# A change to a kernel

A Trainium2 kernel in raw Bass. Each change is traced through the code before it is run; then its result is given, and at the end why.

## The inputs

From the reference program:

~~~python
kernel_name = 'mk_gnn_preln_d4_gnn_r8_c96fd2'
~~~

The reference program's inputs, by name, type and shape:

~~~text
x: float32 [12500, 96]
src: int32 [200000]
dst: int32 [200000]
edge_attr_96: float32 [200000, 96]
L0_gnn_W0: float32 [2, 96, 96]
L0_gnn_b0: float32 [2, 96]
L0_gnn_W1: float32 [2, 96, 96]
L0_gnn_b1: float32 [2, 96]
L0_gnn_W2: float32 [2, 192, 96]
L0_gnn_b2: float32 [2, 96]
L1_gnn_W: float32 [96, 96]
L1_gnn_b: float32 [96]
L2_gnn_W1: float32 [96, 96]
L2_gnn_b1: float32 [96]
L2_gnn_W2: float32 [96, 96]
L2_gnn_b2: float32 [96]
L2_gnn_W3: float32 [96, 96]
L2_gnn_b3: float32 [96]
L3_gnn_Wm1: float32 [192, 96]
L3_gnn_bm1: float32 [96]
L3_gnn_Wm2: float32 [96, 96]
L3_gnn_bm2: float32 [96]
L3_gnn_Wu1: float32 [192, 96]
L3_gnn_bu1: float32 [96]
L3_gnn_Wu2: float32 [96, 96]
L3_gnn_bu2: float32 [96]
~~~

## The kernel

This version passes the check below. Parts that the changes do not touch are left out, as marked.

~~~python
from contextlib import ExitStack
import concourse.bass as bass
from concourse import mybir
F32 = mybir.dt.float32
I32 = mybir.dt.int32
I16 = mybir.dt.int16
F16 = mybir.dt.float16
BF16 = mybir.dt.bfloat16
FP8 = mybir.dt.float8e4
U8 = mybir.dt.uint8
ALU = mybir.AluOpType
ACT = mybir.ActivationFunctionType
AX = mybir.AxisListType.X
N, D = 12500, 96
E = 200000
NT = 98
NPAD = NT * 128
P = 128
TPG = 8
GE = P * TPG
GROUPS = -(-E // GE)
LAST = E - GE
MASKED = (GROUPS * GE - E) // TPG
TAIL = (GROUPS - 1) * GE
TAIL_TILES, TAIL_ROWS = -(-(E - TAIL) // P), (E - TAIL) % P
SHORT = 16 * (TPG - TAIL_TILES)
TAIL_WHOLE = TAIL + (E - TAIL) // P * P
WIN = 128
EXTRA = (N - 1) // WIN
SPLIT = 55
DB = 57
DG = 113
HEAD, SKIP = DB - SPLIT, DG - 108
GG = GROUPS - DG
DT = DG * TPG
TURNS, SLOTS, SIDE = 11, 8, 5
AC = 7
# ... lines 38 to 40 left out
FAR = -1.0e6
# ... lines 42 to 55 left out
CLEAR_AT = (0, 6400, 7957, 9514, 11071, N + WIN)
CONSTANTS = 8 + len(CLEAR_AT) - 1
PREPARE_AT = {32 * c - 22: c for c in range(1, BATCHES)}
SETUP_FD = 8
SETUP_ROWS = SETUP_FD + 7
SETUP_T = SETUP_ROWS + 2 + BATCHES + 2
# ... lines 62 to 75 stand in the diff
LISTS_AT = {1 + 3 * n: n for n in range(12)}
TURN_BATCH_AT = {32 * c - 21 + (FIRST_GROUP_QUAD - 32 * c + 24) % 5 + 5 * n: (c, n) for c in range(1, BATCHES) for n in range(2)}
LEAD = 5
PW, PQ = 3 * D + 2, 3 * D
TURN_AT = 3
HALVES, UNITS = 2, 2 * TURNS
UNIT_AT = 4
# ... lines 83 to 101 stand in the diff
       "clr": (0, 1, 1, 0, 0, 0, 1), "xc": (1, 1, 2, 1, 0, 0, 1), "sq": (1, 1, 2, 1, 0, 0, 1),
       "var": (1, 1, 2, 1, 0, 0, 1), "sd": (1, 1, 2, 1, 0, 0, 1), "read": (0, 1, 1, 1, 1, 1, 1),
       "chain": (3, 3, 7, 5, 1, 1, 6), "h": (1,) * 7, "hi": (1,) * 7, "r1": (1,) * 7, "mid": (1,) * 7, "lo": (1,) * 7, "tab": (1,) * 7, "par": (0, 1, 1, 1, 1, 1, 0),
       "tr": (0, 0, 0, 1, 1, 1, 1), "ev": (0, 0, 0, 1, 1, 1, 1), "pq": (0,) * 6 + (1,), "pqc": (0,) * 6 + (1,),
       "xl": (0, 0, 1, 1, 0, 0, 1), "res": (0, 0, 1, 1, 0, 0, 1), "ht": (0,) * 6 + (1,), "q": (0,) * 6 + (1,)}
def build(nc, t, out):
    ctx = ExitStack()
    with ctx:
        def sb(name, shape, dt=F32):
            return ctx.enter_context(nc.sbuf_tensor(name, shape, dt))
# ... lines 112 to 121 left out
        newparts = [nc.dram_tensor(f"newparts{k}", (P, NT * PQ), BF16, kind="Internal").ap() for k in range(2)]
        part_rows = [parts.rearrange("p (j q) -> (p j) q", q=PQ) for parts in newparts]
# ... lines 124 to 130 left out
        REL = sb("REL", [P, (GROUPS + 1) * TPG])
# ... lines 132 to 147 left out
        GP = [place.bitcast(BF16).rearrange("p (i q) -> p i q", i=TPG) for place in (
# ... lines 149 to 154 left out
        BLK = [work[:, k:k + (NT + 1) * WIN // 4].bitcast(FP8) for k in (2048, 8232)]
        OH = [work[:, k * TPG * WIN:(k + 1) * TPG * WIN].rearrange("p (i w) -> p i w", i=TPG) for k in range(2)]
        OHB = [work[:, k * TPG * WIN // 2:(k + 1) * TPG * WIN // 2].bitcast(BF16).rearrange("p (i w) -> p i w", i=TPG)
# ... lines 158 to 181 left out
        PCOL = sb("PCOL", [P, 1])
        START = sb("START", [P, GROUPS])
# ... lines 184 to 187 left out
        XI = sb("XI", [1, 3 * P], I32)
# ... lines 189 to 223 left out
        BASE_I, LAST_I = rowi[:, :], work[0:1, 7456:7456 + GROUPS].bitcast(I32)
        C_ROW, CX_ROW, BASE_F, NE_ROW = (rowf[:, k * GROUPS:(k + 1) * GROUPS] for k in range(4))
# ... lines 226 to 230 left out
        w_m1 = wt(8, D, 2)
        w_m2 = wt(10)
        w_u1 = [wt(11, D), wt(12, D)]
# ... lines 234 to 239 stand in the diff
        s_x = sem("s_x")
        s_w = sem("s_w")
        s_const = sem("s_const")
# ... lines 243 to 248 left out
        R = {name: sem(f"r_{name}") for name in PER if PER[name][1]}
# ... lines 250 to 255 left out
        p_ld = [sem(f"p_ld{m}") for m in range(AC)]
# ... lines 257 to 274 left out
        e_rows = [sem(f"e_rows{k}") for k in range(PLACE)]
        f_oh, f_sum, f_acc = (sem(n) for n in ("f_oh", "f_sum", "f_acc"))
        f_cp, f_turn = sem("f_cp"), sem("f_turn")
        g_cp, g_turn, s_parts = sem("g_cp"), sem("g_turn"), sem("s_parts")
        s_src = sem("s_src")
        f_rows = [sem(f"f_rows{k}") for k in range(PLACE)]
# ... lines 281 to 286 left out
        d_mm = sem("d_mm")
        d_cp = sem("d_cp")
        d_turn = sem("d_turn")
        d_add = sem("d_add")
# ... lines 291 to 295 left out
        TURN_B, PRE_B, OUT_B = (4, 3), ((5, 6), (2, 3)), (1, 7)
        EWIN = PS[0:D, OUT_B[0], 4 * D:4 * D + WIN]
        PLACES = PS[:, 7, 4 * D:4 * D + WIN]
# ... lines 299 to 307 left out
        def at(s, name, phase):
            return 0 if s is R else UNITS * sum(PER[name][:phase])
# ... lines 310 to 319 left out
        def tiles(half, u):
            if half == 0:
                return u * 5, 5, u * 2
# ... lines 323 to 333 stand in the diff
            return 4 if not isinstance(f, int) or f < FOURS else NT % 4
        def u3(ap, n):
            return ap[:, 0:n * D].rearrange("p (j f) -> p j f", f=D)
        def apart(phase, half, u):
            return phase > 0 and half == 1 and isinstance(u, int) and u == TURNS - 1
        def beside_last(half, u):
            return half == 1 and isinstance(u, int) and u == TURNS - 2
        def stat(s, name, phase, half, u, part):
            if isinstance(u, int) and u == TURNS - 1 and PER[name][phase] == 2:
# ... lines 343 to 365 left out
        def load(eng, etype, ap, hi):
            return nc.values_load(ap, engines=[etype], min_val=0, max_val=hi,
                                  skip_runtime_bounds_check_because=NONE)
        block = ctx.enter_context(nc.Block())
        ET = mybir.EngineType
        @block.sync
        def _(sp):
# ... lines 373 to 375 left out
            sp.dma_start(BASE_I[:, 0:GROUPS - 1], d2[:, :, 0], allow_slow_non_contiguous=True).then_inc(s_rows, 16)
            sp.dma_start(LAST_I[:, 0:GROUPS - 1], d2[:, :, GE - 1], allow_slow_non_contiguous=True).then_inc(s_rows, 16)
            first = (GROUPS - 1) * GE
# ... lines 379 to 412 left out
            for k, name in enumerate(("L2_gnn_b1", "L2_gnn_b2", "L2_gnn_b3")):
                sp.dma_start(b_l2[k], row(t[name]).to_broadcast([P, D])).then_inc(s_w, 16)
            for name, dst in (("dst", REL[:, :].bitcast(I32)), ("src", SRC[:, :])):
# ... lines 416 to 427 left out
                sp.dma_start(tail[:, TAIL_TILES:TPG],
                             t[name][0:P * (TPG - TAIL_TILES)].rearrange("(p i) -> p i", p=P)).then_inc(s_edges, 16)
            def load_pieces(d, b0, m, n):
                sp.wait_ge(d_mm, d * AC + (b0 * AC + m + n))
                sp.nop(nofuse=True)
                sp.dma_start(AB_BYTES[:, m * ACW:(m + n) * ACW], amat_rows[bass.ds(d * P, P), m * ACW:(m + n) * ACW]
                             ).then_inc(d_ld[m], 16)
            def load_block(d, b0):
                for m, n in LOADS:
                    load_pieces(d, b0, m, n)
            def load_parts(a, pieces):
                for m in pieces:
                    w = NT // AC * PQ
                    sp.dma_start(PARTS[:, m * w:(m + 1) * w], newparts[a % 2][:, m * w:(m + 1) * w]).then_inc(p_ld[m], 16)
            def new_parts(a):
                with sp.If(fast > 0):
                    for k in range(2):
# ... lines 445 to 456 stand in the diff
                    load_parts(a, (3, 6))
                with sp.Else():
# ... lines 459 to 462 left out
                    load_parts(a, range(AC))
            sp.wait_ge(s_ready, 1)
            n_extra = load(sp, ET.SP, NX[0:1, 0:1], EXTRA)
# ... lines 466 to 476 left out
            fast = load(sp, ET.SP, FAST[0:1, 0:1], 1)
            new_parts(1)
            with sp.If(fast > 0):
                sp.wait_ge(f_acc, 2 + GG)
                sp.wait_ge(d_add, 1 + DB)
# ... lines 482 to 488 left out
                         ).then_inc(s_deg, 16)
            for a in range(1, 6):
# ... lines 491 to 498 stand in the diff
            def attributes(row):
                return t["edge_attr_96"][bass.ds(row, GE), :].rearrange("(p i) f -> p (i f)", i=TPG)
            def table_window(g, k, reused=True):
                if reused:
                    sp.wait_ge(e_pre, g * 2 - 6)
                base = load(sp, ET.SP, BASE_I[0:1, bass.ds(g, 1)], N - 1)
                sp.dma_start(QW[:, k, :], qtable[bass.ds(base, WIN), :]).then_inc(e_q[k], 16)
            def edge_loads(g, row, k):
                sp.wait_ge(e_sum, g + 1)
                if isinstance(g, int) and g == GROUPS - 1:
                    whole, rest = t["edge_attr_96"][TAIL:TAIL_WHOLE, :], t["edge_attr_96"][TAIL_WHOLE:E, :]
                    sp.dma_start(ATTR[k % 2][:, 0:(TAIL_TILES - 1) * D].rearrange("p (i f) -> p i f", f=D),
                                 whole.rearrange("(i p) f -> p i f", p=P)).then_inc(e_attr[k % 2], 16)
                    sp.dma_start(ATTR[k % 2][0:TAIL_ROWS, (TAIL_TILES - 1) * D:TAIL_TILES * D], rest
# ... lines 513 to 526 left out
            def turned_rows(f):
                n = fours(f)
                sp.dma_start(HT[:, 0:n * P], hturned[:, bass.ds(f * (4 * P), n * P)]).then_inc(z_ht, 16)
                sp.dma_start(XF[:, 0:n * D], xres[:, bass.ds(f * (4 * D), n * D)]).then_inc(z_xl, 16)
# ... lines 531 to 569 left out
            with sp.Else():
                edge_network(False)
                with sp.If(n_extra > 0):
                    sp.wait_ge(e_acc, 2 + GROUPS)
                    with sp.Fori(0, EXTRA) as j:
                        sp.wait_ge(x_acc, j + (6 * EXTRA + 1))
                        base = load(sp, ET.SP, XI[0:1, bass.ds(j + P, 1)], N - 1)
                        row = load(sp, ET.SP, XI[0:1, bass.ds(j + 2 * P, 1)], LAST)
                        sp.dma_start(ATTR[0], attributes(row)).then_inc(x_ld, 16)
                        sp.dma_start(QW[:, 0, :], qtable[bass.ds(base, WIN), :]).then_inc(x_ld, 16)
# ... lines 580 to 586 left out
            sp.dma_start(out[N - N % P:N, :], HF[0:N % P, D:2 * D]).then_inc(z_st, 16)
            sp.wait_ge(z_st, 16 * (FOURS + 3))
        @block.gpsimd
        def _(pool):
            pool.memset(QW[:, :, :], 0.0).then_inc(s_const, 1)
            pool.memset(ones[:, :], 1.0).then_inc(s_const, 1)
            pool.iota(IOI[:, 0:MW], pattern=[[1, MW]], base=0, channel_multiplier=0).then_inc(s_const, 1)
            pool.iota(IOI[:, MW:MW + 1], pattern=[[1, 1]], base=0, channel_multiplier=1).then_inc(s_const, 1)
# ... lines 595 to 598 left out
            pool.affine_select(out=ident[:, :], in_=ident[:, :], compare_op=ALU.not_equal, fill=1.0,
                               base=0, pattern=[[-1, P]], channel_multiplier=1).then_inc(s_const, 1)
# ... lines 601 to 615 left out
            def gather(a, k, i, landed):
                pool.indirect_dma_start(G[:, k, i, 0:D], None, table_rows[a % 2],
                                        bass.IndirectOffsetOnAxis(ap=IDX[:, k, i:i + 1], axis=0)).then_inc(landed, 16)
            def group(a, k, when, idx, landed):
                pool.wait_ge(idx, when)
                pool.nop(nofuse=True)
                for i in range(TPG):
                    gather(a, k, i, landed)
            def extras(a):
                with pool.If(n_extra > 0):
                    with pool.Fori(0, EXTRA) as j:
                        group(a, 0, j + (a * EXTRA + 1), x_idx, x_rows[a // 4])
            def first_tile(g, i):
# ... lines 629 to 648 stand in the diff
                window_rows(1)
                pool.wait_ge(s_parts, 16 * UNITS)
                pool.wait_ge(s_src, 7)
                c = 2
                for g in range(GG):
# ... lines 654 to 656 left out
                    for i in range(tiles_of(g, GG)):
                        rows_of(0, g, i)
            def all_groups(a):
                with pool.Fori(0, GROUPS // 2) as i:
# ... lines 661 to 663 left out
            def aggregation(a):
# ... lines 665 to 667 left out
                with pool.If(fast > 0):
                    if a == 1:
                        for k in range(2):
# ... lines 671 to 678 stand in the diff
                    pool.nop(nofuse=True)
                    all_groups(a)
            def edge_network():
                pool.wait_ge(S["tab"], 16 * done(S, "tab", 6))
                pool.nop(nofuse=True)
                for g in range(GROUPS):
                    if g >= PLACE:
                        pool.wait_ge(e_pre, 2 * (g - PLACE + 1))
                    for n in range(tiles_of(g, GROUPS)):
                        gather_tile(6, g % PLACE, g * TPG + n, n, e_rows[g % PLACE])
# ... lines 689 to 692 left out
            with pool.If(fast == 0):
                pool.wait_ge(f_sum, 2 + GG)
# ... lines 695 to 703 left out
        def _(act):
            def load_in(v):
# ... lines 706 to 710 left out
                if whole_tiles < n:
                    act.dma_start(XIN[v % 4][0:N % P, whole_tiles * D:(whole_tiles + 1) * D],
                                 t["x"][N - N % P:N, :]).then_inc(n_xt, 16)
# ... lines 714 to 765 left out
            def store_rows(s, phase, half, u):
# ... lines 767 to 772 left out
                act.dma_start(tables[phase % 2][:, bass.ds(t0 * D, n * D)], h[:, 0:n * D]).then_inc(s["tab"], 16)
                if PHASES[phase] in ("l0b", "l1", "l2c"):
                    act.dma_start(xres[:, bass.ds(t0 * D, n * D)], xl[:, 0:n * D]).then_inc(s["res"], 16)
# ... lines 776 to 805 left out
            def evict(phase, half, u):
# ... lines 807 to 822 left out
                if PHASES[phase] == "l2c":
                    act.wait_ge(S["ev"], this(S, "ev", phase, v))
                    act.dma_start(hturned[:, bass.ds(t0 * P, n * P)], hts[0:D, 0:n * P]).then_inc(S["ht"], 16)
            def load_x(phase, half, u, first=False):
# ... lines 827 to 833 left out
                if PHASES[phase] != "l0b":
                    act.dma_start(xl[:, 0:n * D], xres[:, bass.ds(t0 * D, n * D)]).then_inc(loaded, 16)
# ... lines 836 to 839 left out
                if cut:
                    act.dma_start(xl[0:N % P, 2 * D:3 * D], src[N - N % P:N, :]).then_inc(n_xt, 16)
# ... lines 842 to 941 left out
            def place_quad(q):
# ... lines 943 to 947 left out
                if q % QUADS == 0 and b >= 2:
                    act.wait_ge(d_mm, AC * b)
                    act.wait_ge(a_st[b % 2], 16 * (b // 2))
                    act.wait_ge(b_chk, 2 * b - 3)
                blocks = BLK[(b + 1) % 2].rearrange("p (j k) -> p j k", k=WIN)
# ... lines 953 to 958 left out
            def first_pass():
                at_r = {0: (0, stage_clear), 1: (0, copy_turned_parts), 4: (0, square), 6: (0, root),
                        8: (0, rows_and_first), 10: (0, second_part), 12: (0, store_parts)}
                for q in range(DB * QUADS):
# ... lines 963 to 966 left out
                    for half, r0 in enumerate((6, 22)):
                        if r == r0 and half == 0:
                            act.wait_ge(d_add, 1 + HEAD + SIDE * i)
                        if r == r0 and half == 1:
                            act.wait_ge(f_acc, 2 + SLOTS * i + UNIT_AT - SKIP)
                        if r - r0 in at_r:
                            at_r[r - r0][1](S, 1, half, i - 1)
                act.wait_ge(d_add, 1 + DB)
                act.wait_ge(f_acc, 2 + GG)
# ... lines 976 to 983 left out
            def nodes(s, phase):
                with act.Fori(0, TURNS - 1) as u:
                    for half in range(HALVES):
                        unit(s, phase, half, u)
                last_x(phase)
                last_units(s, phase)
# ... lines 990 to 1004 stand in the diff
                act.activation(DINV[:, :], DEG[:, :], ACT.Sqrt).then_inc(s_rt, 1)
            def index(g, k, when, used, done, first=0):
                act.wait_ge(used, when)
                act.nop(nofuse=True)
                act.activation(IDX[:, k, :], SRC[:, bass.ds(g * TPG + first * TPG, TPG)], ACT.Copy).then_inc(done, 1)
            def indices(a):
                with act.Fori(0, GROUPS // 2) as i:
                    for k in range(2):
                        index(i * 2 + k, k, i * 2 + (a * GROUPS + k + 1), a_sum, a_idx)
            def copy_turned(when, turned, done):
                act.wait_ge(turned, when)
# ... lines 1016 to 1046 left out
            def extras(a):
                with act.If(n_extra > 0):
# ... lines 1049 to 1052 left out
                    with act.Fori(0, EXTRA) as j:
# ... lines 1054 to 1056 left out
                        act.activation(IDX[:, 0, :], SRC[:, bass.ds(g * TPG, TPG)], ACT.Copy).then_inc(x_idx, 1)
# ... lines 1058 to 1070 left out
            with act.If(fast == 0):
                act.wait_ge(f_sum, 2 + GG)
# ... lines 1073 to 1080 left out
            for a in range(1, 6):
                if a == 1:
                    for k in range(2):
                        act.wait_ge(a_st[k], 16 * ((DB + 1 - k) // 2))
# ... lines 1085 to 1108 left out
        def _(dve):
# ... lines 1110 to 1119 left out
            def link(ins):
                steps[0] += 1
                ins.then_inc(s_dv, 1)
                dve.wait_ge(s_dv, steps[0])
            stt = dve.scalar_tensor_tensor
            top, none, ok, mdeg = (okrow[:, k:k + 1] for k in range(4))
# ... lines 1126 to 1198 left out
            def weights():
                dve.wait_ge(s_pe, 4)
                link(dve.tensor_copy(WTR[0:D, :, 0:D + 1], PS[0:D, 3, 0:4 * P].rearrange("f (c k) -> f c k", c=4)[:, :, 0:D + 1]))
                assert steps[0] == SETUP_TURNED
# ... lines 1203 to 1209 left out
                link(dve.memset(MRING[:, :, MW:MW + 1], 1.0))
            def guards():
                link(dve.tensor_scalar(top, BASE_F[:, DG:DG + 1], float(DB * WIN), None, ALU.is_lt))
# ... lines 1213 to 1220 stand in the diff
                link(dve.tensor_reduce(on_time, NE_ROW[:, 0:ends_n], AX, ALU.min))
                link(dve.tensor_scalar(on_time, on_time, float(4 * WIN), None, ALU.is_ge))
                link(dve.tensor_tensor(ok, ok, on_time, ALU.mult))
                g1 = DG + SLOTS + UNIT_AT - SKIP
                link(stt(out=NE_ROW[:, 0:TURNS - 1], in0=IOF[0:1, 0:TURNS - 1], scalar=-float(4 * WIN),
                         in1=BASE_F[:, g1:g1 + (TURNS - 2) * SLOTS + 1:SLOTS], op0=ALU.mult, op1=ALU.add))
                link(dve.tensor_reduce(on_time, NE_ROW[:, 0:TURNS - 1], AX, ALU.min))
                link(dve.tensor_scalar(on_time, on_time, float((SPLIT + 4) * WIN), None, ALU.is_ge))
                link(dve.tensor_tensor(ok, ok, on_time, ALU.mult))
# ... lines 1230 to 1233 left out
            def edge_lists():
                dve.wait_ge(s_edges, 16 * 12)
                link(dve.tensor_copy(REL[:, :], REL[:, :].bitcast(I32)))
                link(dve.tensor_scalar(REL[:, :], REL[:, :], PCOL[:, 0:1], None, ALU.add))
            def edge_places():
                every = REL[:, 0:GROUPS * TPG].rearrange("p (g i) -> p g i", i=TPG)
                link(dve.tensor_tensor(every, every, START[:, :].unsqueeze(2).to_broadcast([P, GROUPS, TPG]), ALU.subtract))
            def edge_masks():
                general, tail = (REL[:, n * TPG:(n + 1) * TPG] for n in (GROUPS, GROUPS - 1))
                link(dve.tensor_scalar(general, general, START[:, GROUPS - 1:GROUPS], None, ALU.subtract))
# ... lines 1244 to 1249 stand in the diff
                if phase and isinstance(v, int) and v == UNITS - 1:
                    own, first = (r_last, 0) if s is R else (n_last, sum(PER["chain"][1:phase]))
                    ins.then_inc(own, 1)
                    dve.wait_ge(own, first + n[0])
                    return
                first = 0 if s is R else at(s, "chain", phase) - sum(PER["chain"][1:phase])
                ins.then_inc(s["chain"], 1)
                dve.wait_ge(s["chain"], v * PER["chain"][phase] + (first + n[0]))
            def centred(s, phase, half, u, n, src):
# ... lines 1259 to 1261 left out
                then(s, phase, v, n, dve.tensor_scalar(mean, mean, -1.0 / D, None, ALU.mult))
# ... lines 1263 to 1310 left out
            def finish(s, phase, half, u, n, part=0):
# ... lines 1312 to 1319 left out
                if name == "l0a":
                    h_free(s, phase, half, u)
                    dve.tensor_tensor(rows, prod, per_node(inv, size), ALU.mult).then_inc(s["h"], 1)
# ... lines 1323 to 1325 left out
                if name == "l0b" and part == 0:
                    dve.tensor_tensor(xc, prod, per_node(inv, size), ALU.mult).then_inc(s["read"], 1)
# ... lines 1328 to 1336 left out
                dve.scalar_tensor_tensor(out=rows, in0=xc, scalar=0.0,
                                         in1=per_node(dinv if name in ("l2a", "l2b") else inv, size),
                                         op0=ALU.max, op1=ALU.mult).then_inc(s["h"], 1)
# ... lines 1340 to 1346 left out
            def rest(s, phase, half, u):
# ... lines 1348 to 1350 left out
                dve.tensor_tensor(u3(bufs[1] if phase else RIN, size), u3(bufs[6 if PHASES[phase] == "l2c" else 2], size),
                                  parts_of(phase, half, u)[0], ALU.subtract).then_inc(s["r1"], 1)
            def third_part(s, phase, half, u):
# ... lines 1354 to 1357 left out
                dve.tensor_tensor(parts[2], u3(left, size), parts[1], ALU.subtract).then_inc(s["lo"], 1)
# ... lines 1359 to 1509 left out
            def one_hot(dst, rel, places=PLACES):
                return dve.tensor_tensor(dst, places.unsqueeze(1).to_broadcast([P, TPG, WIN]),
                                         rel.unsqueeze(2).to_broadcast([P, TPG, WIN]), ALU.is_equal)
# ... lines 1513 to 1515 left out
            def messages(k, v, outs, done, first=0):
                for b in range(2):
                    dve.wait_ge(outs, v + (b + 1 + first))
                    dve.tensor_tensor(MSG[:, 4 * b:4 * b + 4, :],
                                      PS[:, OUT_B[b], 0:4 * D].rearrange("p (i f) -> p i f", f=D),
                                      ATTR[k][:, 4 * b * D:4 * (b + 1) * D].rearrange("p (i f) -> p i f", f=D),
                                      ALU.mult).then_inc(done, 1)
# ... lines 1523 to 1527 left out
            def make(g, k, when, used, done, first=0, places=PLACES, tiles_of=OH):
                dve.wait_ge(used, when)
                one_hot(tiles_of[k], REL[:, bass.ds(g * TPG + first * TPG, TPG)], places).then_inc(done, 1)
            def add(g, k, v, sums, accs, rows, net=False, first=0, dense=None, accumulated=None):
                base = load(dve, ET.DVE, BASE_I[0:1, bass.ds(g + first, 1)], N - 1)
                dve.wait_ge(sums, v + 3)
                dve.wait_ge(accs, v + 2 if accumulated is None else accumulated)
                if dense is not None:
                    dve.wait_ge(d_add, dense)
                accumulate(rows, base, EWIN if net else PS[0:rows, k, 0:WIN]).then_inc(accs, 1)
            def extras(a, rows, net=False):
                with dve.If(n_extra > 0):
                    with dve.Fori(0, EXTRA) as j:
                        v = j + (a * EXTRA + 1)
                        g = load(dve, ET.DVE, XI[0:1, bass.ds(j, 1)], GROUPS)
                        base = load(dve, ET.DVE, XI[0:1, bass.ds(j + P, 1)], N - 1)
                        dve.wait_ge(x_acc, v)
                        dve.tensor_scalar(XREL[:, :], REL[:, bass.ds(g * TPG, TPG)], SHIFT[:, bass.ds(j, 1)], None,
                                          ALU.subtract).then_inc(x_sub, 1)
                        dve.wait_ge(x_sub, v)
                        one_hot(OH[0], XREL[:, :]).then_inc(x_oh, 1)
                        if net:
                            dve.wait_ge(x_ld, j * 32 + 32)
                            messages(0, j * 2, x_out, x_msg)
                        dve.wait_ge(x_sum, v)
# ... lines 1553 to 1559 stand in the diff
                    dve.tensor_reduce(tile[:, 0:D], PS[:, bank, 0:3 * D].rearrange("p (m f) -> p f m", m=3), AX,
                                      ALU.add).then_inc(d_cp, 1)
                def add_block(d, windows):
                    block_cols = AGG[0:D, block_nodes(d):block_nodes(d) + WIN]
                    dve.wait_ge(d_turn, d + (b0 + 1))
                    dve.wait_ge(f_acc, windows + (g0 + 2))
                    dve.wait_ge(d_add, d + (b0 + 1))
# ... lines 1567 to 1610 stand in the diff
                chains = {}
                def sum_parts(d):
                    tile = DSB[d % 3]
                    dve.wait_ge(d_mm, (d + 2) * AC)
                    dve.tensor_reduce(tile[:, 0:D], PS[:, 2 + d % 2, 0:3 * D].rearrange("p (m f) -> p f m", m=3), AX,
                                      ALU.add)
                    dve.tensor_copy(tile[:, D:D + 1], PS[:, 2 + d % 2, 3 * D:3 * D + 1]).then_inc(d_cp, 1)
                def add_block(d):
                    block_cols = AGG[0:rows, block_nodes(d):block_nodes(d) + WIN]
                    dve.wait_ge(d_turn, d + 1)
                    dve.wait_ge(f_acc, added["groups"] + 2)
                    dve.wait_ge(d_add, d + 1)
                    dve.tensor_tensor(block_cols, block_cols, PS[0:rows, 2 + d % 2, 3 * P:4 * P], ALU.add
                                      ).then_inc(d_add, 1)
                    added["blocks"] += 1
                def sum_group(g):
                    dve.wait_ge(f_sum, g + 3)
# ... lines 1628 to 1694 left out
            def can_be_fast():
                dve.wait_ge(b_chk, 2 * DB)
# ... lines 1697 to 1716 left out
            def all_groups(a, rows):
                g0 = a * GROUPS
# ... lines 1719 to 1737 left out
            def edge_network(units):
# ... lines 1739 to 1756 left out
                dve.tensor_copy(ESTART, START[:, :]).then_inc(e_places, 1)
# ... lines 1758 to 1784 left out
                dve.tensor_tensor(MSG[:, 0:TAIL_TILES, :],
                                  PS[:, OUT_B[0], 0:TAIL_TILES * D].rearrange("p (i f) -> p i f", f=D),
                                  ATTR[1][:, 0:TAIL_TILES * D].rearrange("p (i f) -> p i f", f=D),
                                  ALU.mult).then_inc(e_msg, 1)
# ... lines 1789 to 1800 left out
            with dve.If(fast == 0):
                dve.wait_ge(f_sum, 2 + GG)
# ... lines 1803 to 1826 left out
        def _(pe):
# ... lines 1828 to 1841 left out
            pe.matmul(PS[:, 1, 0:GROUPS], ones[0:1, :], BASE_F, start=True, stop=True).then_inc(s_pe, 1)
# ... lines 1843 to 1848 left out
            pe.wait_ge(s_dv, SETUP_TURNED)
# ... lines 1850 to 1939 left out
            def window_sums(k, rows, done, place=None):
                place = k if place is None else place
# ... lines 1942 to 1950 left out
            def first_layer(k, q, done, tiles_in=TPG):
                for b in range(-(-tiles_in // 4)):
                    bank, n = PRE_B[k][b], min(tiles_in - 4 * b, 4)
# ... lines 1954 to 1960 left out
            def edge_out(v, rel, done, tiles_in=TPG):
                for b in range(-(-tiles_in // 4)):
                    pe.wait_ge(rel, v + (b + 1))
# ... lines 1964 to 1973 left out
            def group(k, v, landed, rows_sem, oh, sums, accs, rows):
                pe.wait_ge(oh, v + 1)
                pe.wait_ge(rows_sem, landed)
                pe.wait_ge(accs, v + 1)
                window_sums(k, rows, sums)
            def all_groups(a, rows):
                with pe.Fori(0, GROUPS // 2) as i:
# ... lines 1981 to 1983 left out
                with pe.If(n_extra > 0):
                    pe.wait_ge(a_acc, 2 + (a + 1) * GROUPS)
                    with pe.Fori(0, EXTRA) as j:
                        pe.wait_ge(x_oh, j + (a * EXTRA + 1))
# ... lines 1988 to 2016 stand in the diff
                        j = m * piece_tiles + jj
                        last = pe.matmul(PS[:, dense_bank(d), 0:PQ], AB[m][:, jj * WIN:(jj + 1) * WIN].bitcast(FP8),
                                         PARTS[:, j * PQ:j * PQ + PQ], start=(j == 0), stop=(j == NT - 1))
                    last.then_inc(d_mm, 1)
                def turn_sums(d):
                    pe.wait_ge(d_cp, d + (b0 + 1))
# ... lines 2023 to 2063 stand in the diff
                    if w % 4 == 0:
                        pe.wait_ge(b_oh, w // 4 + 1)
                    if w >= 3:
# ... lines 2067 to 2070 left out
                def turn_batch(c, n, groups=0):
# ... lines 2072 to 2074 left out
                    pe.wait_ge(f_acc, groups + 2)
                    turned["batches"] += 1
                    values = LOWS if n == 0 else RB[:, P:2 * P]
# ... lines 2078 to 2084 stand in the diff
                    for i in range(n):
                        last = pe.matmul(PS[:, 0, 0:PQ + 1], OHB[g % 2][:, i, :], GP0[:, g % 2, i, 0:PQ + 1],
                                         start=(i == 0), stop=(i == n - 1))
                    last.then_inc(f_sum, 1)
# ... lines 2089 to 2091 left out
                def turn_sums(d):
                    pe.wait_ge(d_cp, d + 1)
                    pe.transpose(PS[0:D + 1, 2 + d % 2, 3 * P:4 * P], DSB[d % 3], ident[:, :]).then_inc(d_turn, 1)
                def beside(q):
                    d, k = divmod(q, QUADS)
# ... lines 2097 to 2117 left out
                for d in range(DB):
                    pe.wait_ge(b_ev, WPB * (d + 1))
                    if d >= 2:
                        pe.wait_ge(d_add, d)
                    w = 0
                    for j in range(NT):
# ... lines 2124 to 2131 left out
                        if j % (NT // AC) == NT // AC - 1:
                            last.then_inc(d_mm, 1)
# ... lines 2134 to 2137 left out
                pe.wait_ge(d_add, 1 + DB)
                pe.wait_ge(s_ones, 1)
                last_units(S, 1)
            def edge_network(units):
                def hidden_layer(g, k, quad):
                    pe.wait_ge(e_oht, g + 1)
                    pe.wait_ge(e_q[k % 4], quad * 16 + (k // 4 + 1) * 16)
                    short = SHORT if isinstance(g, int) and g == GROUPS - 1 else 0
                    pe.wait_ge(e_rows[k % 4], quad * (16 * TPG) + ((k // 4 + 1) * 16 * TPG - short))
                    first_layer(k % 2, k % 4, e_pre, tiles_of(g))
                def tiles_of(g):
                    return TAIL_TILES if isinstance(g, int) and g == GROUPS - 1 else TPG
# ... lines 2150 to 2249 left out
~~~

## The check

Each version is built for the chip and then run in the instruction-level simulator with its race detector on. The run must end, and the outputs must be finite and agree with the reference within bounds. A version can fail by a data race, a semaphore race, a deadlock, NaN or inf, wrong values, a read of memory that it has not written, or a refusal by the build. The simulator fills memory that was never written with NaN and refuses most reads of bytes that still belong to an earlier tile.

## Change 1, to the kernel above

~~~diff
--- before.py
+++ after.py
@@ -62,14 +62,25 @@
 SETUP_EXTRA = SETUP_T + 3 + 18 + 4
 SETUP_ROWI = SETUP_EXTRA + 2 + 6
 SETUP_TURNED = SETUP_ROWI + 1
-SETUP_DONE = SETUP_TURNED + 6 + 3 + 3 + 2 + 4 + 4 + 2 + 7
+SETUP_DONE = SETUP_TURNED + 6 + 3 + 3 + 2 + 4 + 4 + 2 + 7 + 2 * 8
 COUNTED = SETUP_DONE + 4
 DEGREES = COUNTED + 5 + 3
-PIECES_FIRST, PIECES_TENTHS = 10, 48
-def pieces_before(t):
-    if t <= SKIP:
+DENSE = (57, 55, 57, 57, 57, 54)
+FROM = [0 if n == DB else HEAD for n in DENSE]
+FIRST_OF = [2 * n - 1 for n in DENSE]
+GATHERED = [GROUPS - g for g in FIRST_OF]
+BEGIN = [g - 108 for g in FIRST_OF]
+DENSE_0 = [sum(DENSE[:a]) for a in range(7)]
+GATHERED_0 = [sum(GATHERED[:a]) for a in range(7)]
+SPLITS = sorted(set(DENSE) - {DB})
+MASKS = 2
+PIECES_FIRST, PIECES_HUNDREDTHS = 10, {57: 480, 55: 442, 54: 428}
+def pieces_before(a, t):
+    if t <= BEGIN[a]:
         return 0
-    return min(DB * AC, PIECES_FIRST + (t - 1 - SKIP) * PIECES_TENTHS // 10)
+    return min(DENSE[a] * AC, PIECES_FIRST + (t - 1 - BEGIN[a]) * PIECES_HUNDREDTHS[DENSE[a]] // 100)
+def slots_of(a):
+    return range(min(0, BEGIN[a]), TURNS * SLOTS)
 PLACE = 4
 FIRST_QUAD = HEAD * QUADS
 FIRST_GROUP_QUAD = FIRST_QUAD + 5 * SKIP
@@ -83,19 +94,19 @@
 LATE = 3
 FOURS = NT // 4
 UT = 5
-def unit_slots():
+def unit_slots(a):
     slots, free = {}, 0
     for u in range(TURNS - 1):
-        done = (HEAD + SIDE * (u + 1)) * AC + TURN_AT + 1
-        first = max(free, next(t for t in range(TURNS * SLOTS) if pieces_before(t + 1) >= done))
+        done = (HEAD - FROM[a] + SIDE * (u + 1)) * AC + TURN_AT + 1
+        first = max(free, next(t for t in range(TURNS * SLOTS) if pieces_before(a, t + 1) >= done))
         second = max(first + 4, (u + 1) * SLOTS + UNIT_AT)
         slots[0, u], slots[1, u] = first, second
         free = second + 3
     return slots
-UNIT_SLOTS = unit_slots()
-def units_in(t):
-    return [(half, u, t - UNIT_SLOTS[half, u]) for u in range(TURNS - 1) for half in range(HALVES)
-            if 0 <= t - UNIT_SLOTS[half, u] < 4]
+UNIT_SLOTS = [unit_slots(a) for a in range(6)]
+def units_in(a, t):
+    return [(half, u, t - UNIT_SLOTS[a][half, u]) for u in range(TURNS - 1) for half in range(HALVES)
+            if 0 <= t - UNIT_SLOTS[a][half, u] < 4]
 PHASES = ("in", "l0a", "l0b", "l1", "l2a", "l2b", "l2c")
 PRODUCT_AFTER = {"l0b": 1, "l1": 1, "l2a": 1, "l2b": 1, "l2c": 0}
 PER = {"uns": (0, 1, 1, 0, 0, 0, 0), "ags": (0, 1, 1, 1, 1, 1, 1), "hts": (0, 1, 1, 0, 0, 0, 0), "out": (0, 1, 1, 1, 1, 1, 1),
@@ -234,6 +245,8 @@
         w_u2 = wt(13)
         b_l2 = [wt(14 + k, P) for k in range(3)]
         bcols = sb("bcols", [D, 2])
+        MASKED_REL = sb("MASKED_REL", [P, len(SPLITS), MASKS * TPG])
+        BELOW = sb("BELOW", [P, MASKS, TPG])
         PS = ctx.enter_context(nc.psum_tensor("PS", [P, 8, 512], F32))
         s_edges = sem("s_edges")
         s_rows = sem("s_rows")
@@ -323,11 +336,12 @@
             return u * 4 + SPLIT, 3 if isinstance(u, int) and u == TURNS - 1 else 4, u * 2 + 1
         def block_nodes(d):
             return (d + SPLIT if d < HEAD else d - HEAD) * WIN
-        def place_of(g):
-            return (g + SKIP) % PLACE
-        def landed(g, passes=0):
-            every = -(-(GG - g % PLACE) // PLACE)
-            return (passes * every + g // PLACE + 1) * 16 * TPG
+        def place_of(a, g):
+            return (g + BEGIN[a]) % PLACE
+        def landed(a, g):
+            place = place_of(a, g)
+            earlier = sum(place_of(b, n) == place for b in range(a) for n in range(GATHERED[b]))
+            return (earlier + g // PLACE + 1) * 16 * TPG
         def rows_dram(ap, t0, n):
             return ap[bass.ds(t0 * P, n * P), :].rearrange("(j p) f -> p j f", p=P)
         def fours(f):
@@ -445,12 +459,12 @@
                         sp.wait_ge(a_st[k], 16 * ((DB + 1 - k) // 2))
                     sp.wait_ge(S["par"], prev16(S, "par", a, UNITS - 3))
                     for m in range(AC):
-                        sp.wait_ge(d_mm, a * DB * AC + m + 1)
+                        sp.wait_ge(d_mm, DENSE_0[a] * AC + m + 1)
                         if m not in (3, 6):
                             load_parts(a, (m,))
                         for first, n in LOADS:
                             if m == first + n - 1:
-                                load_pieces(0, a * DB, first, n)
+                                load_pieces(FROM[a], DENSE_0[a] - FROM[a], first, n)
                     if a < 3:
                         sp.wait_ge(S["uns"], done(S, "uns", a))
                     sp.wait_ge(S["par"], 16 * done(S, "par", a))
@@ -491,8 +505,8 @@
                 if a > 1:
                     new_parts(a)
                 with sp.If(fast > 0):
-                    with sp.Fori(1, DB) as d:
-                        load_block(d, a * DB)
+                    with sp.Fori(FROM[a] + 1, FROM[a] + DENSE[a]) as d:
+                        load_block(d, DENSE_0[a] - FROM[a])
             sp.wait_ge(s_const, 1)
             sp.dma_start(qtable[NPAD:NPAD + WIN, :], QW[:, 1, :]).then_inc(s_x, 16)
             sp.wait_ge(s_x, 16)
@@ -629,20 +643,20 @@
                 tile = (DG + g) * TPG + i
                 pool.indirect_dma_start(GP0[:, g % 2, i, 0:PQ], None, part_rows[0],
                                         bass.IndirectOffsetOnAxis(ap=SRC[:, tile:tile + 1], axis=0)
-                                        ).then_inc(f_rows[place_of(g)], 16)
+                                        ).then_inc(f_rows[place_of(0, g)], 16)
             def gather_tile(a, k, tile, i, landed):
                 pool.indirect_dma_start(G[:, k, i, 0:D], None, table_rows[a % 2],
                                         bass.IndirectOffsetOnAxis(ap=SRC[:, tile:tile + 1], axis=0)).then_inc(landed, 16)
             def rows_of(a, g, i):
                 if i == 0 and (a or g > 1):
-                    pool.wait_ge(f_sum, a * GG + g - 1 if a else g + 1)
+                    pool.wait_ge(f_sum, GATHERED_0[a] + g - 1 if a else g + 1)
                 if a == 0:
                     first_tile(g, i)
                 else:
-                    tile = (DG + g) * TPG + i
-                    pool.indirect_dma_start(GP[place_of(g)][:, i, :], None, part_rows[a % 2],
+                    tile = (FIRST_OF[a] + g) * TPG + i
+                    pool.indirect_dma_start(GP[place_of(a, g)][:, i, :], None, part_rows[a % 2],
                                             bass.IndirectOffsetOnAxis(ap=SRC[:, tile:tile + 1], axis=0)
-                                            ).then_inc(f_rows[place_of(g)], 16)
+                                            ).then_inc(f_rows[place_of(a, g)], 16)
             def tiles_of(g, groups):
                 return TPG if g < groups - 1 else TAIL_TILES
             def first_aggregation():
@@ -671,8 +685,8 @@
                             pool.wait_ge(a_st[k], 16 * ((DB + 1 - k) // 2))
                     pool.wait_ge(S["par"], 16 * done(S, "par", a))
                     pool.nop(nofuse=True)
-                    for g in range(GG):
-                        for i in range(tiles_of(g, GG)):
+                    for g in range(GATHERED[a]):
+                        for i in range(tiles_of(g, GATHERED[a])):
                             rows_of(a, g, i)
                 with pool.Else():
                     pool.wait_ge(S["tab"], 16 * done(S, "tab", a))
@@ -990,15 +1004,15 @@
             def beside(a):
                 if a == 1:
                     degrees()
-                for t in range(TURNS * SLOTS):
-                    for half, u, q in units_in(t):
+                for t in slots_of(a):
+                    for half, u, q in units_in(a, t):
                         if q == 0 and half == 0:
-                            act.wait_ge(d_add, a * DB + HEAD + SIDE * (u + 1) + 1)
+                            act.wait_ge(d_add, DENSE_0[a] + HEAD - FROM[a] + SIDE * (u + 1) + 1)
                         if q == 0 and half == 1:
-                            act.wait_ge(f_acc, a * GG + SLOTS * (u + 1) + UNIT_AT - SKIP + 2)
+                            act.wait_ge(f_acc, GATHERED_0[a] + SLOTS * (u + 1) + UNIT_AT - BEGIN[a] + 2)
                         step(S, a + 1, q, half, u)
-                act.wait_ge(d_add, 1 + (a + 1) * DB)
-                act.wait_ge(f_acc, 2 + (a + 1) * GG)
+                act.wait_ge(d_add, 1 + DENSE_0[a + 1])
+                act.wait_ge(f_acc, 2 + GATHERED_0[a + 1])
                 last_units(S, a + 1, True)
             def degrees():
                 act.wait_ge(s_dv, DEGREES)
@@ -1213,8 +1227,16 @@
                 link(dve.tensor_scalar(none, C_ROW[:, GROUPS - 1:GROUPS], 0.0, None, ALU.is_equal))
                 link(dve.tensor_tensor(ok, top, none, ALU.mult))
                 clear_of, on_time = okrow[:, 6:7], okrow[:, 7:8]
-                link(dve.tensor_scalar(clear_of, BASE_F[:, DG:DG + 1], float((SPLIT - UT) * WIN), None, ALU.is_ge))
+                g1 = min(FIRST_OF)
+                link(dve.tensor_scalar(clear_of, BASE_F[:, g1:g1 + 1], float((SPLIT - UT) * WIN), None, ALU.is_ge))
                 link(dve.tensor_tensor(ok, ok, clear_of, ALU.mult))
+                for split in SPLITS:
+                    g1 = 2 * split - 1
+                    link(dve.tensor_scalar(top, BASE_F[:, g1:g1 + 1], float(split * WIN), None, ALU.is_lt))
+                    link(dve.tensor_tensor(ok, ok, top, ALU.mult))
+                    g1 += MASKS
+                    link(dve.tensor_scalar(top, BASE_F[:, g1:g1 + 1], float(split * WIN), None, ALU.is_ge))
+                    link(dve.tensor_tensor(ok, ok, top, ALU.mult))
                 ends_n, g1 = FOURS - 1, SLOTS + LATE
                 link(stt(out=NE_ROW[:, 0:ends_n], in0=IOF[0:1, 0:ends_n], scalar=-float(4 * WIN),
                          in1=BASE_F[:, g1:g1 + (ends_n - 1) * SLOTS + 1:SLOTS], op0=ALU.mult, op1=ALU.add))
@@ -1244,6 +1266,15 @@
                 link(dve.memset(general[0:MASKED, :], FAR))
                 link(dve.memset(tail[:, TAIL_TILES:TPG], FAR))
                 link(dve.memset(tail[TAIL_ROWS:P, TAIL_TILES - 1:TAIL_TILES], FAR))
+                for n, split in enumerate(SPLITS):
+                    g1 = 2 * split - 1
+                    rel = REL[:, g1 * TPG:(g1 + MASKS) * TPG].rearrange("p (g i) -> p g i", i=TPG)
+                    link(dve.tensor_tensor(BELOW[:, :, :], rel, START[:, g1:g1 + MASKS].unsqueeze(2).to_broadcast(
+                        [P, MASKS, TPG]), ALU.add))
+                    link(dve.tensor_scalar(BELOW[:, :, :], BELOW[:, :, :], PCOL[:, 0:1], None, ALU.subtract))
+                    link(dve.tensor_scalar(BELOW[:, :, :], BELOW[:, :, :], float(split * WIN), FAR, ALU.is_lt, ALU.mult))
+                    link(dve.tensor_tensor(MASKED_REL[:, n, :].rearrange("p (g i) -> p g i", i=TPG), rel, BELOW[:, :, :],
+                                           ALU.add))
                 assert steps[0] == SETUP_DONE
             def then(s, phase, v, n, ins):
                 n[0] += 1
@@ -1553,7 +1584,14 @@
                         accumulate(rows, base, EWIN if net else PS[0:rows, 0, 0:WIN]).then_inc(x_acc, 1)
                     dve.wait_ge(x_acc, (a + 1) * EXTRA + 1)
             def beside(a):
-                g0, b0 = a * GG, a * DB
+                g0, b0 = GATHERED_0[a], DENSE_0[a] - FROM[a]
+                def make_own(g, bank, when):
+                    if DENSE[a] == DB or g >= MASKS:
+                        make(g, bank, when, f_sum, f_oh, first=FIRST_OF[a], tiles_of=OHB)
+                        return
+                    dve.wait_ge(f_sum, when)
+                    one_hot(OHB[bank], MASKED_REL[:, SPLITS.index(DENSE[a]), g * TPG:(g + 1) * TPG], PLACES
+                            ).then_inc(f_oh, 1)
                 def sum_parts(d):
                     bank, tile = dense_bank(d), dense_tile(d)
                     dve.wait_ge(d_mm, d * AC + (b0 + 2) * AC)
@@ -1567,44 +1605,44 @@
                     dve.tensor_tensor(block_cols, block_cols, PS[0:D, dense_bank(d), 3 * P:4 * P], ALU.add
                                       ).then_inc(d_add, 1)
                 def window(t):
-                    g = t - SKIP
+                    g = t - BEGIN[a]
                     dve.wait_ge(f_sum, g + (g0 + 3))
                     dve.tensor_reduce(WSB[t % 2], PS[:, t % 2, 0:3 * D].rearrange("p (m f) -> p f m", m=3), AX,
                                       ALU.add).then_inc(f_cp, 1)
-                    if g + 2 < GG:
-                        make(g + 2, t % 2, g + (g0 + 3), f_sum, f_oh, first=DG, tiles_of=OHB)
+                    if g + 2 < GATHERED[a]:
+                        make_own(g + 2, t % 2, g + (g0 + 3))
                 def add_window(g, k, blocks):
-                    base = load(dve, ET.DVE, BASE_I[0:1, bass.ds(g + DG, 1)], N - 1)
+                    base = load(dve, ET.DVE, BASE_I[0:1, bass.ds(g + FIRST_OF[a], 1)], N - 1)
                     dve.wait_ge(f_turn, g + (g0 - GG + 1))
                     dve.wait_ge(f_acc, g + (g0 + 2))
-                    dve.wait_ge(d_add, blocks + (b0 + 1))
+                    dve.wait_ge(d_add, blocks + (DENSE_0[a] + 1))
                     accumulate(D, base, PS[0:D, k, 3 * P:4 * P]).then_inc(f_acc, 1)
                 def slot(t):
-                    pieces = range(pieces_before(t), pieces_before(t + 1))
-                    blocks = max(0, (pieces_before(t) - TURN_AT - 1) // AC)
-                    if t > SKIP:
-                        add_window(t - 1 - SKIP, (t - 1) % 2, blocks)
-                    for half, u, q in units_in(t):
+                    pieces = range(pieces_before(a, t), pieces_before(a, t + 1))
+                    blocks = max(0, (pieces_before(a, t) - TURN_AT - 1) // AC)
+                    if t > BEGIN[a]:
+                        add_window(t - 1 - BEGIN[a], (t - 1) % 2, blocks)
+                    for half, u, q in units_in(a, t):
                         step(S, a + 1, q, False, half, u)
                     for piece in pieces:
-                        d, m = divmod(piece, AC)
-                        if m == TURN_AT and d:
-                            add_block(d - 1, max(0, t - SKIP))
+                        n, m = divmod(piece, AC)
+                        if m == TURN_AT and n:
+                            add_block(FROM[a] + n - 1, max(0, t - BEGIN[a]))
                         if m == AC - 1:
-                            sum_parts(d)
-                    if t >= SKIP:
+                            sum_parts(FROM[a] + n)
+                    if t >= BEGIN[a]:
                         window(t)
-                    for half, u, q in units_in(t):
+                    for half, u, q in units_in(a, t):
                         step(S, a + 1, q, True, half, u)
                 for k in range(2):
-                    make(k, (k + SKIP) % 2, g0 + 2, f_sum, f_oh, first=DG, tiles_of=OHB)
+                    make_own(k, (k + BEGIN[a]) % 2, g0 + 2)
                 ready(a)
-                for t in range(TURNS * SLOTS):
+                for t in slots_of(a):
                     if a == 1 and t == SLOTS:
                         degrees()
                     slot(t)
-                add_block(DB - 1, GG - 1)
-                add_window(GG - 1, (SLOTS - 1) % 2, DB)
+                add_block(FROM[a] + DENSE[a] - 1, GATHERED[a] - 1)
+                add_window(GATHERED[a] - 1, (SLOTS - 1) % 2, DENSE[a])
                 last_units(S, a + 1)
             def first_pass():
                 rows, added = D + 1, {"blocks": 0, "groups": 0}
@@ -1988,29 +2026,29 @@
                         pe.wait_ge(x_rows[a // 4], j * (16 * TPG) + (a % 4 * EXTRA + 1) * 16 * TPG)
                         window_sums(0, rows, x_sum)
             def with_dense(a):
-                g0, b0 = a * GG, a * DB
+                g0, b0 = GATHERED_0[a], DENSE_0[a] - FROM[a]
                 piece_tiles = NT // AC
                 def gathered(t):
-                    g = t - SKIP
+                    g = t - BEGIN[a]
                     pe.wait_ge(f_oh, g0 + g + 1)
-                    short = 0 if t % PLACE != PLACE - 1 else SHORT * (a + (g == GG - 1))
-                    pe.wait_ge(f_rows[t % PLACE], landed(g, a) - short)
+                    short = 0 if t % PLACE != PLACE - 1 else SHORT * (a + (g == GATHERED[a] - 1))
+                    pe.wait_ge(f_rows[t % PLACE], landed(a, g) - short)
                     pe.wait_ge(f_acc, g0 + g + 1)
-                    tiles_in = TAIL_TILES if g == GG - 1 else TPG
+                    tiles_in = TAIL_TILES if g == GATHERED[a] - 1 else TPG
                     for n in range(tiles_in):
                         last = pe.matmul(PS[:, t % 2, 0:PQ], OHB[t % 2][:, n, :], GP[t % PLACE][:, n, :],
                                          start=(n == 0), stop=(n == tiles_in - 1))
                     last.then_inc(f_sum, 1)
                 def turn_window(t):
-                    pe.wait_ge(f_cp, g0 - GG + t - SKIP + 1)
+                    pe.wait_ge(f_cp, g0 - GG + t - BEGIN[a] + 1)
                     pe.transpose(PS[0:D, t % 2, 3 * P:4 * P], WSB[t % 2], ident[:, :]).then_inc(f_turn, 1)
                 def piece(d, m):
                     if m in LOADED:
                         pe.wait_ge(d_ld[m], d * 16 + (b0 - DB + 1) * 16)
                     if m == 0:
                         pe.wait_ge(d_add, d + b0)
-                    if d == 0:
-                        pe.wait_ge(d_add, b0 + 1)
+                    if d == FROM[a]:
+                        pe.wait_ge(d_add, DENSE_0[a] + 1)
                         pe.wait_ge(p_ld[m], 16 * a)
                     pe.nop(nofuse=True)
                     for jj in range(piece_tiles):
@@ -2023,41 +2061,41 @@
                     pe.transpose(PS[0:D, dense_bank(d), 3 * P:4 * P], dense_tile(d)[:, 0:D], ident[:, :]
                                  ).then_inc(d_turn, 1)
                 def slot(t):
-                    for half, u, q in units_in(t):
+                    for half, u, q in units_in(a, t):
                         if q == 0:
                             step(S, a + 1, 0, False, half, u)
-                    first, end = pieces_before(t), pieces_before(t + 1)
+                    first, end = pieces_before(a, t), pieces_before(a, t + 1)
                     for p in range(first, end):
-                        d, m = divmod(p, AC)
-                        if m == TURN_AT and d:
-                            turn_sums(d - 1)
+                        n, m = divmod(p, AC)
+                        if m == TURN_AT and n:
+                            turn_sums(FROM[a] + n - 1)
                         if p == AC:
                             pe.wait_ge(S["read"], done(S, "read", a))
                             name = "hts" if a < 3 else "ev"
                             pe.wait_ge(S[name], done(S, name, a))
-                        piece(d, m)
-                        if p == first and t > SKIP:
+                        piece(FROM[a] + n, m)
+                        if p == first and t > BEGIN[a]:
                             turn_window(t - 1)
                         if p == min(first + PRODUCT_AFTER[PHASES[a + 1]], end - 1):
                             products(t)
                     if first == end:
-                        if t > SKIP:
+                        if t > BEGIN[a]:
                             turn_window(t - 1)
                         products(t)
-                    if t >= SKIP:
+                    if t >= BEGIN[a]:
                         gathered(t)
-                    for half, u, q in units_in(t):
+                    for half, u, q in units_in(a, t):
                         if q > 0:
                             step(S, a + 1, q, True, half, u)
                 def products(t):
-                    for half, u, q in units_in(t):
+                    for half, u, q in units_in(a, t):
                         if q == 1:
                             step(S, a + 1, 0, True, half, u)
-                for t in range(TURNS * SLOTS):
+                for t in slots_of(a):
                     slot(t)
-                turn_sums(DB - 1)
+                turn_sums(FROM[a] + DENSE[a] - 1)
                 turn_window(TURNS * SLOTS - 1)
-                pe.wait_ge(d_add, 1 + b0 + DB)
+                pe.wait_ge(d_add, 1 + DENSE_0[a + 1])
                 last_units(S, a + 1)
             def first_pass():
                 def build_window(w):
@@ -2078,7 +2116,7 @@
                     pe.transpose(TURNED_B, values.bitcast(F32), ident[:, :]).then_inc(b_tr, 1)
                 def gathered(g):
                     pe.wait_ge(f_oh, g + 1)
-                    pe.wait_ge(f_rows[place_of(g)], landed(g) - (SHORT if g == GG - 1 else 0))
+                    pe.wait_ge(f_rows[place_of(0, g)], landed(0, g) - (SHORT if g == GG - 1 else 0))
                     pe.wait_ge(f_acc, g + 2)
                     pe.wait_ge(b_bt, turned["batches"])
                     n = TPG if g < GG - 1 else TAIL_TILES
~~~

### Trace

1. The hunks in order.
- Constants: `SETUP_DONE` gains `2 * 8`. `DENSE`, `FROM`, `FIRST_OF`, `GATHERED`, `BEGIN` and the prefix sums appear, and `pieces_before(a, t)` and `slots_of(a)` are per pass.
- `unit_slots(a)`, `UNIT_SLOTS`, `units_in(a, t)`: unit placement per pass.
- SBUF: `MASKED_REL` (2·16·4 = 128 B per partition) and `BELOW` (64 B).
- Helpers: `place_of(a, g)`, `landed(a, g)` for `GP` and `f_rows`.
- SP: waits on `d_mm`, loads into `AB_BYTES`, range of blocks.
- Pool: first group, place, `f_sum` wait, group count.
- ACT: `d_add` and `f_acc` thresholds.
- DVE: guards, masked lists, `beside(a)` (`OHB`, `WSB`, `AGG`, banks 0 and 1, dense banks).
- PE: `with_dense(a)` and `first_pass` naming.

2. Constants. `GROUPS` = 196, `GG` = 83, `DG` = 113, `HEAD` = 2, `SKIP` = 5. `FIRST_OF` = 113, 109, 113, 113, 113, 107. `GATHERED` = 83, 87, 83, 83, 83, 89. `BEGIN` = 5, 1, 5, 5, 5, -1. `FROM` = 0, 2, 0, 0, 0, 2. `DENSE_0` = 0, 57, 112, 169, 226, 283, 337. Slots end at t = 87, so the last g is 87 - `BEGIN` = 86, 82, 88, each equal to `GATHERED[a] - 1`. Every group gets a slot.

3. Do the pieces finish? Pass 1: 10 + 86·442//100 = 390 ≥ 385. Pass 5: 10 + 88·428//100 = 386 ≥ 378. A 57 pass: 10 + 82·4.8 = 403 ≥ 399. All finish by t = 88. The slot t = `BEGIN` always gets pieces 0 to 9, even t = -1, since `pieces_before(5, 0)` = 10.

4. Are edges counted once? With `FROM` = 2, `block_nodes` gives tiles 0 to 54 (pass 1, d = 2..56) or 0 to 53 (pass 5, d = 2..55). The guard requires `BASE_F[109] < 55 * WIN`, so every earlier group of the sorted list lies below the split. `BASE_F[111] >= 55 * WIN` leaves only groups 109 and 110 to mask. For 54 the groups are 107 and 108. Dense tiles up to 53 or 54 have all their edges before group 113. No edge is lost or doubled. If a guard fails, `ok` is 0 and the general path is selected.

5. The masked list. `REL` is dst + `PCOL` - `START`. `BELOW` adds `START`, subtracts `PCOL`, giving dst; then `is_lt`, `mult` by `FAR` gives 0 or -1e6; the last add masks. All integers are below 2^24, within the exact range for the FP32 arithmetic that the Trainium skill's VectorE page describes. Slices are [P, 2, 8] on both sides. `START` there is the same one `edge_places` subtracts. Each instruction goes through `link`, so a semaphore orders each same-engine read after write.

6. Link count. Guards add 4 per split, masks 4 per split: 16 = `2 * 8`. Are the guards after `SETUP_TURNED`? The terms 3, 2, 4, 4 match top/none/ok, the `clear_of` pair and two groups of four in `guards`; 7 matches lists 2, places 1, masks 4. The constant sits in the right sum, so the assertion holds.

7. Dense semaphores. `b0` = `DENSE_0[a] - FROM[a]`, so d + `b0` = `DENSE_0` + n. Block n is complete at `d_mm` = (`DENSE_0` + n + 2)·7, which is `sum_parts`' wait. Pass 1, n = 0: `d_ld` wait is 2·16 + (55 - 57 + 1)·16 = 16, the first load. Pass 2, d = 0: (112 - 57 + 1)·16 = 896 = 56 loads, 55 of them from pass 1. Pass 5, d = 2: 32 + (281 - 57 + 1)·16 = 3632 = 227 loads; the earlier passes made 55 + 57·3 = 226. SP's `Fori(FROM + 1, FROM + DENSE)` gives d = 3..56, or 3..55. Closed.

8. Does starting at d = 2 change a buffer's turn? Parity is kept, but `dense_bank` and `dense_tile` are left out. If the tile is d % 3, d = 56 and the next d = 2 both take tile 2. The old tile's transpose was waited on through `d_turn` by the final `add_block`, and PE waits `d_add >= DENSE_0[a] + 1` before the new block. No overlap follows.

9. `f_rows`. Last slot t = 87 is place 3 in each pass, so `SHORT * (a + ...)` on place 3 remains right. `landed` sums earlier groups by place and adds g//4 + 1. Pass 5, g = 0: place (-1) % 4 = 3, and t % `PLACE` = 3. Within a pass Pool's wait `GATHERED_0 + g - 1` means group g - 4 is summed. For g < 4 the place may belong to a later old group (place 1 in pass 1 was slot 85), but `S["par"]` complete needs the last unit, which follows all `f_acc`. Closed by that wait.

10. One-hots and windows. `f_oh` wait `g0 + g + 1` matches the order of `make_own`. Banks (k + `BEGIN`) % 2 match t % 2, with -1 giving 1. Does group 0 on bank 1 meet the old last window, also bank 1, since `f_acc >= g0 + 1` leaves it out? PE also waits `f_oh >= g0 + 1`, made on DVE after that window's add. ACT also waits `f_acc >= 2 + GATHERED_0[a]` before the last units, on which the later parts depend. Closed. `f_cp` and `f_turn` use `g0 - GG`, and `GG` is `GATHERED[0]`.

11. `AGG` order. `add_block` waits `f_acc >= g0 + 2 + (t - BEGIN)`, exactly the windows added by then; pass 5, t = -1 gives 0. `add_window` waits `blocks + DENSE_0 + 1`; with 11 pieces done, blocks = 1, the add at p = 10. Last: add block with `GATHERED - 1`, then window with `DENSE`. All reached.

12. Early groups now touch tiles near 53 and 54, in the last half-0 unit (tiles 50 to 54). Can this meet the previous phase's writes? Piece p = 7 is in slot `BEGIN`, before `gathered`, and PE waits there for `S["read"]` and `hts` or `ev` complete. The first sum, and so DVE's add, follows. Can it meet this phase's unit 9 (tiles 45 to 49)? The guard `BASE_F[107] >= 50 * WIN` excludes it. The stage and clear lines are left out.

13. Units. Pass 1: u = 0 at 8 and 12; u = 7 at 63 and 68; u = 9 at 79 and 84, ending at 87. Pass 5: 6 and 12; u = 1 at 15 and 20; u = 9 at 80 and 84. Half 0 needs 5(u + 1) blocks; ACT waits that number plus 1. Half 1 waits windows before slot 8(u + 1) + 4, which DVE adds at the start of that slot. The old code also had tight slots (14, 84). `degrees()` on DVE precedes slot 8, the first unit of pass 1, and ACT's degree wait comes first, so they do not cross.

14. End thresholds. ACT and PE wait `1 + DENSE_0[a + 1]`; pass 5: 338 = 1 + 337. `f_acc` ends at 2 + 508. A left-out wait still using 6·`DB` would hang, but none is printed. Space grows by 192 B; the total cannot be formed.

15. No printed line fails. The riskiest new access is the early window add on tiles 53 and 54, closed by PE's `p == AC` waits and the `clear_of` guard moved to group 107. The forecast is a pass, with the residue in the left-out lines.

Verdict before the run: it passes the check (chance of passing: 84 in 100).

### Result

The version passed the check.

## Why change 1 passed

A near version deadlocked:

~~~text
DeadlockException: Deadlock detected!
simulate(): machine quiescent with 7 timeline(s) still parked — deadlock:
  Core 0: PE waits for DVE, DVE waits for PE.
  The program has branches, so an instruction said to be still to come may never run.
  Core 0: PE is stuck at I-102030 (EventSemaphore, just before kernel.py:1927): n_pqc (Sem131) is 20 and must be >= 21. DVE I-48903 (TensorCopy, kernel.py:1396) would add 1, but comes 24 instructions after I-48858, where DVE is stuck; 5 more instructions would add to it.
[cut]
~~~

From that version to this one:

~~~diff
--- before.py
+++ after.py
@@ -75,5 +75,5 @@
 SPLITS = sorted(set(DENSE) - {DB})
 MASKS = 2
-PIECES_FIRST, PIECES_HUNDREDTHS = 10, {57: 480, 55: 442, 54: 424}
+PIECES_FIRST, PIECES_HUNDREDTHS = 10, {57: 480, 55: 442, 54: 428}
 def pieces_before(a, t):
     if t <= BEGIN[a]:
~~~

The easiest break is the last turn of pass 5, where a unit needs four slots and the loop ends at 87. `units_in` keeps a unit active while `t - UNIT_SLOTS[a][half, u]` is 0 to 3, and `slots_of` stops at `TURNS * SLOTS` = 88, exclusive. For u = 9 in pass 5, `done` = (2 - 2 + 50)·7 + 4 = 354.

At 428, `pieces_before(5, t + 1)` = 10 + (t + 1)·428//100 gives 352 at t = 79 and 356 at t = 80. So `first` = 80, `second` = max(84, 84) = 84, and the parts run in 84 to 87.

At 424, t = 80 gives 353, one piece short. `first` = 81, `second` = 85, and part q = 3 falls on slot 88, which is never traced. The pieces still finish (10 + 373 = 383, against 378), so only the unit is cut. `last_units` then follows with a part of the previous unit missing. PE stops with `n_pqc` at 20, needing 21, and DVE and PE wait on each other. `pqc` is counted only in the last phase, which is pass 5. The instructions that part q = 3 issues are in lines left out, so the steps from the missing part to this wait are not printed.

The deciding rule comes from the code: `second + 3` must be at most 87, and no printed assertion enforces it.

The trace in hindsight. The forecast was right. Step 13 decided it: "u = 9 at 80 and 84" for pass 5 recounts correctly, and 84 + 3 = 87 is the last slot. It stated the end at 87 only for pass 1 and did not note that pass 5 had no slot to spare. Step 3 checked only that pieces finish, which 424 also satisfies. The last step ranked tiles 53 and 54 as riskiest instead. Step 8 guessed at `dense_tile`, step 12 left the stage and clear lines open, and step 14 left other thresholds open. The pass shows no failure from them in the simulator; the chip was not run.

To carry over. When a rate sets where multi-slot work starts in an unrolled schedule, compute the last unit's start plus its length against the loop's end for each pass, separately from whether the feeding work completes.
